# In-degree scaling moved into the layer-0 dense eviction, a reordered Vector convert/evict loop in `dense`, and K/V/Q table stores grouped into four pieces

A Trainium2 kernel in raw Bass, reviewed for correctness before it was run.

## The reference

~~~python
import numpy as np
import jax
import jax.numpy as jnp
def _softmax(x, axis=-1):
    return jax.nn.softmax(x, axis=axis)
def _gelu(x):
    return jax.nn.gelu(x, approximate=True)
def _silu(x):
    return jax.nn.silu(x)
def _sigmoid(x):
    return jax.nn.sigmoid(x)
def _layernorm(x, axis=-1, eps=1e-05):
    m = jnp.mean(x, axis=axis, keepdims=True)
    v = jnp.var(x, axis=axis, keepdims=True)
    return (x - m) / jnp.sqrt(v + eps)
def _scatter_add(tgt, idx, src, axis=0):
    return tgt.at[idx].add(src)
def _segment_sum(src, seg, n):
    return jax.ops.segment_sum(src, seg, n)
kernel_name = 'mk_gnn_resnorm_d4_gnn_r32_14f152'
def setup_inputs(seed: int=0):
    np.random.seed(seed)
    _w = jnp.asarray
    def _rec_inputs():
        import jax
        import jax.numpy as jnp
        _gk = jax.random.key(seed)
        x = -0.0001006 + 1 * jax.random.normal(jax.random.fold_in(_gk, 1), (3125, 96), jnp.float32)
        _s = jax.random.randint(jax.random.fold_in(_gk, 2), (50000,), 0, 3125, jnp.int32)
        _d = jax.random.randint(jax.random.fold_in(_gk, 3), (50000,), 0, 3125, jnp.int32)
        _loop = jnp.arange(3125, dtype=jnp.int32)
        src = jnp.concatenate([_s, _d, _loop])
        dst = jnp.concatenate([_d, _s, _loop])
        _o = jnp.argsort(dst, stable=True)
        src = src[_o]
        dst = dst[_o]
        edge_attr_96 = 5.93493e-05 + 1.00006 * jax.random.normal(jax.random.fold_in(_gk, 12), (103125, 96), jnp.float32)
        return (x, src, dst, edge_attr_96)
    x, src, dst, edge_attr_96 = _rec_inputs()
    def _L0_gnn_setup():
        import jax, jax.numpy as jnp
        import numpy as np
        N_NODES = 50000
        N_EDGES = 25000
        D = 96
        key = jax.random.key(seed)
        k_x, k_src, k_dst, k_ws, k_wn = jax.random.split(key, 5)
        x = jax.random.normal(k_x, (N_NODES, D), dtype=jnp.float32)
        src = jax.random.randint(k_src, (N_EDGES,), 0, N_NODES, dtype=jnp.int32)
        dst = jax.random.randint(k_dst, (N_EDGES,), 0, N_NODES, dtype=jnp.int32)
        W_self = jax.random.normal(k_ws, (D, D), dtype=jnp.float32) / np.sqrt(D)
        W_neigh = jax.random.normal(k_wn, (D, D), dtype=jnp.float32) / np.sqrt(D)
        b = jnp.zeros((D,), dtype=jnp.float32)
        return {'x': x, 'src': src, 'dst': dst, 'W_self': W_self, 'W_neigh': W_neigh, 'b': b}
    _L0_gnn_all = _L0_gnn_setup()
    _L0_gnn_in = {k: v for k, v in _L0_gnn_all.items() if k in ('W_self', 'W_neigh', 'b')}
    del _L0_gnn_all
    def _L1_gnn_setup():
        import jax, jax.numpy as jnp
        import numpy as np
        N_NODES = 50000
        N_EDGES = 25000
        IN_DIM = 96
        NUM_HEADS = 8
        HEAD_DIM = IN_DIM // NUM_HEADS
        key = jax.random.key(seed)
        ks = jax.random.split(key, 11)
        s = 1.0 / np.sqrt(IN_DIM)
        return {'x': jax.random.normal(ks[0], (N_NODES, IN_DIM), dtype=jnp.float32), 'edge_index': jax.random.randint(ks[1], (2, N_EDGES), 0, N_NODES, dtype=jnp.int64), 'edge_attr': jax.random.normal(ks[2], (N_EDGES, IN_DIM), dtype=jnp.float32), 'Wq': jax.random.normal(ks[3], (IN_DIM, IN_DIM), dtype=jnp.float32) * s, 'bq': jax.random.normal(ks[4], (IN_DIM,), dtype=jnp.float32) * s, 'Wk': jax.random.normal(ks[5], (IN_DIM, IN_DIM), dtype=jnp.float32) * s, 'bk': jax.random.normal(ks[6], (IN_DIM,), dtype=jnp.float32) * s, 'We': jax.random.normal(ks[7], (IN_DIM, IN_DIM), dtype=jnp.float32) * s, 'be': jax.random.normal(ks[8], (IN_DIM,), dtype=jnp.float32) * s, 'Wv': jax.random.normal(ks[9], (IN_DIM, IN_DIM), dtype=jnp.float32) * s, 'bv': jax.random.normal(ks[10], (IN_DIM,), dtype=jnp.float32) * s}
    _L1_gnn_all = _L1_gnn_setup()
    _L1_gnn_in = {k: v for k, v in _L1_gnn_all.items() if k in ('Wq', 'bq', 'Wk', 'bk', 'We', 'be', 'Wv', 'bv')}
    del _L1_gnn_all
    def _L2_gnn_setup():
        import jax, jax.numpy as jnp
        import numpy as np
        N_NODES = 50000
        N_EDGES = 25000
        IN_FEATS = 96
        OUT_FEATS = 96
        key = jax.random.key(seed)
        k1, k2, k3, k4, k5 = jax.random.split(key, 5)
        feat = jax.random.normal(k1, (N_NODES, IN_FEATS), dtype=jnp.float32)
        weight = jax.random.normal(k2, (IN_FEATS, OUT_FEATS), dtype=jnp.float32) * 0.05
        bias = jax.random.normal(k3, (OUT_FEATS,), dtype=jnp.float32) * 0.05
        src = jax.random.randint(k4, (N_EDGES,), 0, N_NODES, dtype=jnp.int64 if jax.config.jax_enable_x64 else jnp.int32)
        dst = jax.random.randint(k5, (N_EDGES,), 0, N_NODES, dtype=jnp.int64 if jax.config.jax_enable_x64 else jnp.int32)
        return {'feat': feat, 'weight': weight, 'bias': bias, 'src': src, 'dst': dst}
    _L2_gnn_all = _L2_gnn_setup()
    _L2_gnn_in = {k: v for k, v in _L2_gnn_all.items() if k in ('weight', 'bias')}
    del _L2_gnn_all
    def _L3_gnn_setup():
        import jax, jax.numpy as jnp
        import numpy as np
        N_NODES = 50000
        N_EDGES = 25000
        D_IN = 96
        D_OUT = 96
        key = jax.random.key(seed)
        k1, k2, k3, k4, k5, k6 = jax.random.split(key, 6)
        x = jax.random.normal(k1, (N_NODES, D_IN), dtype=jnp.float32)
        edge_index = jax.random.randint(k2, (2, N_EDGES), 0, N_NODES, dtype=jnp.int32)
        W_lin = jax.random.normal(k3, (D_OUT, D_IN), dtype=jnp.float32) * 0.1
        b_lin = jax.random.normal(k4, (D_OUT,), dtype=jnp.float32) * 0.1
        W_root = jax.random.normal(k5, (D_OUT, D_IN), dtype=jnp.float32) * 0.1
        b_root = jax.random.normal(k6, (D_OUT,), dtype=jnp.float32) * 0.1
        return {'x': x, 'edge_index': edge_index, 'W_lin': W_lin, 'b_lin': b_lin, 'W_root': W_root, 'b_root': b_root}
    _L3_gnn_all = _L3_gnn_setup()
    _L3_gnn_in = {k: v for k, v in _L3_gnn_all.items() if k in ('W_lin', 'b_lin', 'W_root', 'b_root')}
    del _L3_gnn_all
    return {'x': x, 'src': src, 'dst': dst, 'edge_attr_96': edge_attr_96, 'L0_gnn_W_self': _L0_gnn_in['W_self'], 'L0_gnn_W_neigh': _L0_gnn_in['W_neigh'], 'L0_gnn_b': _L0_gnn_in['b'], 'L1_gnn_Wq': _L1_gnn_in['Wq'], 'L1_gnn_bq': _L1_gnn_in['bq'], 'L1_gnn_Wk': _L1_gnn_in['Wk'], 'L1_gnn_bk': _L1_gnn_in['bk'], 'L1_gnn_We': _L1_gnn_in['We'], 'L1_gnn_be': _L1_gnn_in['be'], 'L1_gnn_Wv': _L1_gnn_in['Wv'], 'L1_gnn_bv': _L1_gnn_in['bv'], 'L2_gnn_weight': _L2_gnn_in['weight'], 'L2_gnn_bias': _L2_gnn_in['bias'], 'L3_gnn_W_lin': _L3_gnn_in['W_lin'], 'L3_gnn_b_lin': _L3_gnn_in['b_lin'], 'L3_gnn_W_root': _L3_gnn_in['W_root'], 'L3_gnn_b_root': _L3_gnn_in['b_root']}
def reference(x, src, dst, edge_attr_96, L0_gnn_W_self, L0_gnn_W_neigh, L0_gnn_b, L1_gnn_Wq, L1_gnn_bq, L1_gnn_Wk, L1_gnn_bk, L1_gnn_We, L1_gnn_be, L1_gnn_Wv, L1_gnn_bv, L2_gnn_weight, L2_gnn_bias, L3_gnn_W_lin, L3_gnn_b_lin, L3_gnn_W_root, L3_gnn_b_root):
    import jax
    import jax.numpy as jnp
    def _L0_gnn_ref(x, src, dst, W_self, W_neigh, b):
        import jax, jax.numpy as jnp
        import numpy as np
        N_NODES = 50000
        N_EDGES = 25000
        D = 96
        n = x.shape[0]
        msg = x[src]
        neigh_sum = jax.ops.segment_sum(msg, dst, num_segments=n)
        deg = jax.ops.segment_sum(jnp.ones(src.shape, x.dtype), dst, num_segments=n)
        h_neigh = neigh_sum / jnp.maximum(deg, 1.0)[:, None]
        return x @ W_self + h_neigh @ W_neigh + b
    def _L1_gnn_ref(x, edge_index, edge_attr, Wq, bq, Wk, bk, We, be, Wv, bv):
        import jax, jax.numpy as jnp
        import numpy as np
        N_NODES = 50000
        N_EDGES = 25000
        IN_DIM = 96
        NUM_HEADS = 8
        HEAD_DIM = IN_DIM // NUM_HEADS
        N = x.shape[0]
        H, D = (NUM_HEADS, HEAD_DIM)
        Q_h = (x @ Wq + bq).reshape(N, H, D)
        K_h = (x @ Wk + bk).reshape(N, H, D)
        V_h = (x @ Wv + bv).reshape(N, H, D)
        E = (edge_attr @ We + be).reshape(-1, H, D)
        src_idx = edge_index[0]
        dst_idx = edge_index[1]
        src = K_h[src_idx]
        dest = Q_h[dst_idx]
        score = src * dest / jnp.sqrt(jnp.asarray(D, x.dtype))
        score = score * E
        score = jnp.exp(jnp.clip(score.sum(-1, keepdims=True), -5.0, 5.0))
        msg = V_h[src_idx] * score
        wV = jax.ops.segment_sum(msg, dst_idx, num_segments=N)
        Z = jax.ops.segment_sum(score, dst_idx, num_segments=N)
        h_out = wV / (Z + 1e-06)
        return h_out.reshape(N, H * D)
    def _L2_gnn_ref(feat, weight, bias, src, dst):
        import jax, jax.numpy as jnp
        import numpy as np
        N_NODES = 50000
        N_EDGES = 25000
        IN_FEATS = 96
        OUT_FEATS = 96
        N = feat.shape[0]
        ones = jnp.ones(src.shape, dtype=feat.dtype)
        out_deg = jnp.clip(jax.ops.segment_sum(ones, src, num_segments=N), 1.0)
        in_deg = jnp.clip(jax.ops.segment_sum(ones, dst, num_segments=N), 1.0)
        feat_n = feat * (out_deg ** (-0.5))[:, None]
        agg = jax.ops.segment_sum(feat_n[src], dst, num_segments=N)
        rst = agg @ weight
        rst = rst * (in_deg ** (-0.5))[:, None]
        return rst + bias
    def _L3_gnn_ref(x, edge_index, W_lin, b_lin, W_root, b_root):
        import jax, jax.numpy as jnp
        import numpy as np
        N_NODES = 50000
        N_EDGES = 25000
        D_IN = 96
        D_OUT = 96
        src, dst = (edge_index[0], edge_index[1])
        n = x.shape[0]
        deg = jax.ops.segment_sum(jnp.ones(src.shape[0], dtype=x.dtype), dst, num_segments=n)
        dinv = jax.lax.rsqrt(jnp.maximum(deg, 1.0))
        norm = dinv[src] * dinv[dst]
        h = x @ W_lin.T + b_lin
        msgs = h[src] * norm[:, None]
        agg = jax.ops.segment_sum(msgs, dst, num_segments=n)
        out = agg + x @ W_root.T + b_root
        return jax.nn.relu(out)
    edge_index = jnp.stack([src, dst])
    x = _layernorm(x + _L0_gnn_ref(x, src, dst, L0_gnn_W_self, L0_gnn_W_neigh, L0_gnn_b), axis=-1)
    x = _layernorm(x + _L1_gnn_ref(x, edge_index, edge_attr_96, L1_gnn_Wq, L1_gnn_bq, L1_gnn_Wk, L1_gnn_bk, L1_gnn_We, L1_gnn_be, L1_gnn_Wv, L1_gnn_bv), axis=-1)
    x = _layernorm(x + _L2_gnn_ref(x, L2_gnn_weight, L2_gnn_bias, src, dst), axis=-1)
    x = _layernorm(x + _L3_gnn_ref(x, edge_index, L3_gnn_W_lin, L3_gnn_b_lin, L3_gnn_W_root, L3_gnn_b_root), axis=-1)
    return x
_drawn_inputs = setup_inputs
def setup_inputs(seed=0):
    import zlib
    import numpy as np
    out = dict(_drawn_inputs(seed))
    spreads = {'L0_gnn_b': (0.0, 0.1)}
    factors = {}
    for name, (base, spread) in spreads.items():
        noise = np.random.default_rng([zlib.crc32(name.encode()), seed]).standard_normal(out[name].shape)
        drawn = base * np.exp(spread * noise) if base else spread * noise
        out[name] = jnp.asarray(drawn.astype(out[name].dtype))
    for name, factor in factors.items():
        out[name] = (out[name] * factor).astype(out[name].dtype)
    return out
~~~

## The kernel before

This version passed the check below.

Parts that the change does not touch are left out, as marked.

~~~python
import concourse.bass as bass
from concourse import mybir
from contextlib import ExitStack
def residual_gnn_kernel(nc, x_in, src_in, dst_in, ea_in, w_self, w_neigh, w_kvq, w_edge, w_gcn, w_lin_root, out, n_nodes, n_edges):
    fp32, bf16, i32 = mybir.dt.float32, mybir.dt.bfloat16, mybir.dt.int32
    fp16, u8 = mybir.dt.float16, mybir.dt.uint8
    ALU, ACT, AX = mybir.AluOpType, mybir.ActivationFunctionType, mybir.AxisListType.X
    P = 128
    D = 96
    H = 8
    HD = D // H
    NB = x_in.shape[0] // P
    NR = NB * P
    NT = src_in.shape[1]
    G = 5
    CG = 6
    CT = G * CG
    C = NT // CT
    HT = CT // 2
    KV_RING = 3
    USED0 = KV_RING + 1
    QSCALE = float(HD) ** -0.5
    PAD_DST = 1 << 20
    LAST_BASE = NR - P
    PASSES_MAX = (n_nodes - 1) // P + 1
    NH = (n_nodes + P - 1) // P
    SW = 16
    BT = 3
    BC = NT // BT
    NP = NB // 2
    KEYS = NH * SW
    ACT_H = 15
    ctx = ExitStack()
    with ctx:
        def sb(name, shape, dt=fp32):
            return ctx.enter_context(nc.sbuf_tensor(name, shape, dt))
        def pb(name, shape, dt=fp32):
            return ctx.enter_context(nc.psum_tensor(name, shape, dt))
        def sem(name):
            return ctx.enter_context(nc.semaphore(name))
        kv_tab = nc.dram_tensor("kv_tab", [NR, 2 * D], fp32, kind="Internal").ap()
        q_tab = nc.dram_tensor("q_tab", [NR, 3 * D], bf16, kind="Internal").ap()
        t2_tab = nc.dram_tensor("t2_tab", [NR, D], fp32, kind="Internal").ap()
        t3_tab = nc.dram_tensor("t3_tab", [NR, D], fp32, kind="Internal").ap()
        WA = D + 1
        WT = D + H
        sums = {0: nc.dram_tensor("sum0", [NR, WA], fp32, kind="Internal").ap(),
                1: nc.dram_tensor("sum1", [NR, WT], fp32, kind="Internal").ap(),
                2: nc.dram_tensor("sum2", [NR, WA], fp32, kind="Internal").ap(),
                3: nc.dram_tensor("sum3", [NR, WA], fp32, kind="Internal").ap()}
        tables = {0: x_in, 2: t2_tab, 3: t3_tab}
        def rows(ap):
            return ap.rearrange("(b p) d -> p b d", p=P)
        ident = sb("ident", [P, P])
# ... lines 55 to 96 left out
        MID, LOW, HIGH, ONE = 0, D, 2 * D, 3 * D
# ... lines 98 to 108 left out
        prod = carve(2 * G * D).rearrange("p (u n) -> p u n", u=2)
        r3 = area[:, (KV_RING * 2 * D + 2 * P) * G:][:, 0:NB * D].rearrange("p (b d) -> p b d", d=D)
        block_b = area[:, 0:NH * P].bitcast(bf16).rearrange("p (u h n) -> p u h n", u=2, h=NH)
        BR = 4
        key_oh = area[:, 0:BR * BT * KEYS // 2].bitcast(bf16).rearrange("p (u t n) -> p u t n", u=BR, t=BT)
        lo_oh = area[:, BR * BT * KEYS // 2:][:, 0:BR * BT * P].bitcast(bf16).rearrange("p (u n t) -> p u n t", u=BR, n=P)
        carry_oh = area[:, BR * BT * (KEYS // 2 + P):][:, 0:NH * BC // 2].bitcast(bf16).rearrange("p (h c) -> p h c", h=NH)
        w_self_t = sb("w_self_t", [D + 1, D])
        w_neigh_t = sb("w_neigh_t", [D, D])
        w_kvq_t = sb("w_kvq_t", [D + 1, 3 * D])
        w_edge_t = sb("w_edge_t", [D + 1, D])
        w_gcn_t = sb("w_gcn_t", [D + 1, D])
        w_lr_t = sb("w_lr_t", [D + 1, 2 * D])
        xs = sb("xs", [P, 2, 4, D])
        xT = sb("xT", [D + 1, 2, 4 * P])
        bn = sb("bn", [P, NB, 6])
        idx = sb("idx", [P, 2, HT], i32)
        oh_b = sb("oh_b", [P, 2, G, P], bf16)
        ohT = sb("ohT", [P, 2, G, P], bf16)
        q_land = sb("q_land", [P, 3 * D], bf16)
        q_win = sb("q_win", [P, 3 * D], bf16)
        sc = sb("sc", [P, 2, G * H])
        msg = sb("msg", [P, 2, G, WT])
        flush = sb("flush", [P, WT])
        lo_f = dst_f
        oh_hi = sb("oh_hi", [P, 2, G, NB], bf16)
        bank = [pb(f"bank{i}", [P, 512]) for i in range(8)]
        E_ps = [bank[0], bank[1]]
# ... lines 137 to 161 left out
        class Agg:
            def __init__(self, k):
# ... lines 164 to 172 left out
                self.go = sem(n + "table_ready")
                self.step = sem(n + "dve_step")
        L = {k: Agg(k) for k in range(4)}
        A = L[1]
        A.q_ready, A.qwin = sem("L1_q_loaded"), sem("L1_q_window")
        A.ea_ready = [sem(f"L1_ea_ready{i}") for i in range(KV_RING)]
        A.e_done, A.ohT_ps, A.ohT_sb, A.q_done = sem("L1_e"), sem("L1_ohT_ps"), sem("L1_ohT_sb"), sem("L1_q")
        A.oh32, A.t1, A.t2, A.red, A.sc, A.exp, A.seg = (sem("L1_oh32"), sem("L1_t1"), sem("L1_t2"), sem("L1_red"),
                                                         sem("L1_scores"), sem("L1_exp"), sem("L1_segment"))
        n_go, n_staged, n_tr, n_xT = sem("node_input"), sem("node_staged"), sem("node_transposed"), sem("node_xT")
        n_mm, n_ev, n_step = sem("node_product"), sem("node_evicted"), sem("node_dve_step")
        n_ea, n_bn, n_split = sem("node_evicted_act"), sem("node_statistics"), sem("node_split_step")
        s_kv_stored, s_q_stored = sem("kv_rows_stored"), sem("q_rows_stored")
        s_pool_split, d_free = sem("pool_split_step"), sem("dense_area_free")
        s_norm_in, s_norm = sem("norm_input"), sem("norm_act_done")
        NL = 14
        sums_half = [sem("sums1_first_half"), sem("sums1_second_half")]
        d_tail, s_scaled = sem("dense_residual"), sem("edge_sums_scaled")
        SPLIT = 4
        s_sqrt_in, s_sqrt = sem("sqrt_input"), sem("sqrt_done")
        s_t2, s_t3, s_final = sem("t2_ready"), sem("t3_ready"), sem("final_ready")
        s_stored = sem("stored")
        s_waited = sem("waited")
        sums_whole = [sem(f"sums{k}_whole") for k in range(4)]
        sums_loaded = [sem(f"sums{k}_loaded") for k in range(4)]
        def passes(eng):
            eng.wait_ge(s_base, 1)
            span = eng.value_load(span_i[0:1, 0:1], min_val=0, max_val=n_nodes - 1)
            return eng.snap(span // P + 1, min_val=1, max_val=PASSES_MAX)
        def load_bad(eng):
            eng.wait_ge(s_bad, 1)
            return eng.value_load(bad_i[0:1, 0:1], min_val=0, max_val=1)
        def load_firsts(eng, c):
            return nc.values_load_multi_w_load_instructions(first_i[0:1, bass.ds(c, BR)], engines=[eng.engine],
                                                            min_val=0, max_val=n_nodes)[1]
        def wait_alone(eng, s, value):
            eng.wait_ge(s, value)
            eng.sem_inc(s_waited, 1)
        @block.sync
        def _(sp):
            sp.dma_start(dst_all[:, :], dst_in).then_inc(s_in_e, 16)
            sp.dma_start(src_all[:, :], src_in).then_inc(s_in_e, 16)
            sp.dma_start(xa[:, :, :], rows(x_in)).then_inc(s_in_x, 16)
            for t, w in ((w_self_t, w_self), (w_neigh_t, w_neigh), (w_kvq_t, w_kvq), (w_edge_t, w_edge),
                         (w_gcn_t, w_gcn), (w_lr_t, w_lin_root)):
                sp.dma_start(t[:, :], w).then_inc(s_in_w, 16)
            sp.wait_ge(s_zeros, 1)
            for k in range(4):
                w = sums[k].shape[1]
                sp.dma_start(sums[k].rearrange("(p b) d -> p (b d)", p=P),
                             agg[:, :, :].rearrange("p b d -> p (b d)")[:, 0:NB * w]).then_inc(s_zeroed, 16)
            npass = passes(sp)
            def load_idx(a, it, c, h):
                sp.wait_ge(a.used, it * CG + h * (CG // 2) + 1)
                sp.dma_start(idx[:, h, :], src_in[:, bass.ds(c * CT + h * HT, HT)]).then_inc(a.idx_ready[h], 16)
            def aggregate(k):
                a = L[k]
# ... lines 230 to 234 left out
            def attention():
                a = A
                sp.wait_ge(a.go, 1)
                with sp.Fori(0, npass) as p:
                    wait_alone(sp, a.pass_ready, p + 1)
                    with sp.Fori(0, C) as c:
# ... lines 241 to 243 left out
                        sp.wait_ge(a.qwin, it + 1)
                        sp.dma_start(q_land[:, :], q_tab[bass.ds(b, P), :]).then_inc(a.q_ready, 16)
                        for g in range(CG):
                            if g == CG // 2:
                                load_idx(a, it, c, 1)
                            sp.wait_ge(a.e_done, it * CG + g + 1)
                            sp.dma_start(ea[0:D, g % KV_RING, :],
                                         ea_in[:, bass.ds(c * (CT * P) + g * (G * P), G * P)]
                                         ).then_inc(a.ea_ready[g % KV_RING], 16)
            def load_sums(k, w):
                sp.wait_ge(sums_whole[k], 1)
                sp.dma_start(agg[:, :, 0:w], rows(sums[k])).then_inc(sums_loaded[k], 16)
            bad = load_bad(sp)
            with sp.If(bad):
                aggregate(0)
                load_sums(0, WA)
            with sp.Fori(0, NP) as i:
                sp.wait_ge(n_ea, i + 3)
                sp.dma_start(rows(kv_tab)[:, bass.ds(i * 2, 2), :], kv_new[:, bass.ds(i * 2, 2), :]).then_inc(s_kv_stored, 16)
                sp.wait_ge(n_split, i * SPLIT + SPLIT)
                sp.dma_start(rows(q_tab)[:, bass.ds(i * 2, 2), :],
                             parts[:, bass.ds(i * 2, 2), 0:3 * D]).then_inc(s_q_stored, 16)
            sp.wait_ge(s_q_stored, 16 * NP)
            attention()
            sp.wait_ge(sums_whole[1], 1)
            for half in (slice(0, NP), slice(NP, NB)):
                sp.dma_start(agg[:, half, 0:WT], rows(sums[1])[:, half, :]).then_inc(sums_half[half.start // NP], 16)
            with sp.If(bad):
                sp.wait_ge(s_t2, 1)
                sp.dma_start(rows(t2_tab), ya[:, :, :]).then_inc(s_tab2, 16)
                sp.wait_ge(s_tab2, 16)
                sp.sem_inc(L[2].go, 1)
                aggregate(2)
                load_sums(2, WA)
            with sp.If(bad):
                sp.wait_ge(s_t3, 1)
                sp.dma_start(rows(t3_tab), ya[:, :, :]).then_inc(s_tab3, 16)
                sp.wait_ge(s_tab3, 16)
                sp.sem_inc(L[3].go, 1)
                aggregate(3)
                load_sums(3, WA)
# ... lines 285 to 292 left out
        def _(pool):
            nc.gpsimd.memset(ident[:, :], 0.0).then_inc(s_pool, 1)
            nc.gpsimd.iota(iota_i[:, :], [[1, P]], base=0, channel_multiplier=0).then_inc(s_pool, 1)
            nc.gpsimd.iota(key_i[:, :], [[1, KEYS]], base=0, channel_multiplier=0).then_inc(s_pool, 1)
            pool.wait_ge(s_pool, 1)
            nc.gpsimd.affine_select(out=ident[:, :], in_=ident[:, :], compare_op=ALU.not_equal, fill=1.0, base=0,
                                    pattern=[[-1, P]], channel_multiplier=1).then_inc(s_ident, 1)
            nc.gpsimd.memset(counts[:, :, :].rearrange("p h n -> p (h n)").bitcast(i32), 0).then_inc(b_clear, 1)
            pool.wait_ge(s_in_x, 16)
            nc.gpsimd.tensor_copy(parts[:, :, HIGH:HIGH + D], xa[:, :, :]).then_inc(s_pool_split, 1)
            pool.wait_ge(s_pool_split, 1)
            nc.gpsimd.tensor_tensor(ya[:, :, :], xa[:, :, :], parts[:, :, HIGH:HIGH + D],
                                    ALU.subtract).then_inc(s_pool_split, 1)
            pool.wait_ge(s_pool_split, 2)
            nc.gpsimd.tensor_copy(parts[:, :, MID:MID + D], ya[:, :, :]).then_inc(s_pool_split, 1)
            pool.wait_ge(s_pool_split, 3)
            nc.gpsimd.tensor_tensor(parts[:, :, LOW:LOW + D], ya[:, :, :], parts[:, :, MID:MID + D],
                                    ALU.subtract).then_inc(s_pool_split, 1)
            npass = passes(pool)
            def add_window(a, k, w, b, n):
                pool.wait_ge(a.flush_ready, n + 1)
                pool.dma_start(sums[k][bass.ds(b, P), :], flush[:, 0:w], accum_op=ALU.add).then_inc(a.flushed, 16)
            def run(k, table, w_row, w_sum):
                a = L[k]
                if k == 1:
                    pool.wait_ge(s_kv_stored, 16 * NP)
                else:
                    pool.wait_ge(a.go, 2 if k else 1)
                with pool.Fori(0, npass) as p:
                    wait_alone(pool, a.pass_ready, p + 1)
                    with pool.Fori(0, C) as c:
                        it = pool.snap(p * C + c)
                        for g in range(CG):
                            h = g // (CG // 2)
                            if g % (CG // 2) == 0:
                                pool.wait_ge(a.idx_ready[h], (it + 1) * 16)
                            wait_alone(pool, a.used, it * CG + g + 2)
                            for j in range(G):
                                col = (g % (CG // 2)) * G + j
                                pool.indirect_dma_start(
                                    kv[:, g % KV_RING, j, 0:w_row], None, table,
                                    bass.IndirectOffsetOnAxis(ap=idx[:, h, col:col + 1], axis=0)
                                    ).then_inc(a.gathered[g % KV_RING], 16)
# ... lines 336 to 339 left out
                    add_window(a, k, w_sum, b, p * (C + 1) + C)
                pool.wait_ge(a.flushed, npass * (16 * (C + 1)))
                nc.gpsimd.sem_inc(sums_whole[k], 1)
            pool.wait_ge(s_zeroed, 64)
            bad = load_bad(pool)
            with pool.If(bad):
# ... lines 346 to 352 left out
        def _(act):
# ... lines 354 to 356 left out
            def write_window(c, u, first):
                    act.wait_ge(b_mm, c + BR + 1)
                    act.wait_ge(b_wr, c + BR)
                    nc.scalar.copy(counts[:, :, bass.ds(first, SW)],
                                   bank[u][:, 0:KEYS].rearrange("p (h n) -> p h n", n=SW)).then_inc(b_wr, 1)
            with act.Fori(0, BC // BR) as i:
                firsts = load_firsts(act, i * BR)
                for w in range(BR):
                    write_window(i * BR + w, w, firsts[w])
            firsts = load_firsts(act, BC // BR * BR)
            for w in range(BC % BR):
                write_window(BC // BR * BR + w, w, firsts[w])
            def dense(m):
                def convert(b, u):
                    act.wait_ge(d_mm, b + (m * NH + 1))
                    nc.scalar.copy(block_b[:, u, 0:ACT_H, :], counts[:, 0:ACT_H, bass.ds(b * P, P)]).then_inc(d_ca, 1)
                def evict(b, u):
                    act.wait_ge(d_mm, b + (m * NH + 3))
                    if m == 0:
                        nc.scalar.copy(agg[:, bass.ds(b, 1), 0:WA].rearrange("p o d -> p (o d)"),
                                       N_o[u][:, HIGH:HIGH + WA]).then_inc(d_ea, 1)
                    else:
                        nc.scalar.activation(agg[:, bass.ds(b, 1), 0:D].rearrange("p o d -> p (o d)"),
                                             N_o[u][:, HIGH:HIGH + D], ACT.Copy,
                                             scale=dinv_in[:, bass.ds(b, 1)]).then_inc(d_ea, 1)
                act.wait_ge(d_free, m + 1)
                convert(0, 0)
                with act.Fori(0, NH // 2) as i:
                    for u in range(2):
                        convert(i * 2 + (u + 1), 1 - u)
                        evict(i * 2 + u, u)
                evict(NH - 1, 0)
            npass = passes(act)
            def node(m, ins, out2=None):
                def stage(i, u):
                    act.wait_ge(n_tr, i + (m * NP + 1))
                    for k, src in enumerate(ins):
                        last = nc.scalar.copy(xs[:, u, 2 * k:2 * k + 2, :], src[:, bass.ds(i * 2, 2), 0:D])
                    last.then_inc(n_staged, 1)
                def copy_transposes(i, u):
                    act.wait_ge(n_tr, i + (m * NP + 3))
                    act.wait_ge(n_mm, i + (m * NP + 1))
                    w = 2 * len(ins) * P
                    nc.scalar.copy(xT[0:D, u, 0:w], N_t[u][0:D, 0:w]).then_inc(n_xT, 1)
                def evict(i, u):
                    if out2 is not None:
                        act.wait_ge(n_mm, i + (m * NP + 3))
                        w = out2.shape[2]
                        nc.scalar.copy(out2[:, bass.ds(i * 2, 2), :],
                                       N_2[u][:, 0:2 * w].rearrange("p (q d) -> p q d", q=2)).then_inc(n_ea, 1)
                act.wait_ge(n_go, m + 1)
                stage(0, 0)
                stage(1, 1)
# ... lines 410 to 426 left out
            def normalise():
                root(stat[:, 2, :])
                norms[0] += 1
                act.wait_ge(s_norm_in, norms[0])
                for b in range(NL, NB):
                    last = nc.scalar.activation(xa[:, b, :], ya[:, b, :], ACT.Identity, bias=stat[:, 1, b:b + 1],
                                                scale=stat[:, 3, b:b + 1])
                last.then_inc(s_norm, 1)
            dense(0)
            bad = load_bad(act)
            root(dinv_in[:, :])
            node(0, [xa, agg])
            normalise()
            node(1, [xa], kv_new)
            a = A
            nc.scalar.preload_act_table(ACT.Exp)
            act.wait_ge(s_kv_stored, 16 * NP)
            nc.scalar.copy(ea[D:D + 1, :, :].rearrange("p r n -> p (r n)"),
                           ones[D:D + 1, 0:1].broadcast_to([1, KV_RING * G * P])).then_inc(a.go, 1)
            with act.Fori(0, npass) as p:
                with act.Fori(0, C) as c:
                    it = act.snap(p * C + c)
                    act.wait_ge(a.q_ready, (it + 1) * 16)
                    act.wait_ge(a.q_done, it * CG + 2)
                    nc.scalar.copy(q_win[:, :], q_land[:, :]).then_inc(a.qwin, 1)
                    for g in range(CG):
                        u, n = g % 2, it * CG + g
                        act.wait_ge(a.ohT_ps, n + 3)
                        act.wait_ge(a.q_done, n + 1)
                        nc.scalar.copy(ohT[:, u, :, :].rearrange("p g n -> p (g n)"), T_ps[u][:, 0:G * P]).then_inc(a.ohT_sb, 1)
                        act.wait_ge(a.seg, n + 1)
                        nc.scalar.copy(oh[:, u, :, :].rearrange("p g n -> p (g n)"),
                                       oh_b[:, u, :, :].rearrange("p g n -> p (g n)")).then_inc(a.oh32, 1)
                        act.wait_ge(a.sc, n + 1)
# ... lines 461 to 463 left out
                    act.wait_ge(a.flushed, (p * (C + 1) + c + 1) * 16)
                    nc.scalar.copy(flush[:, 0:WT], acc[:, 0:WT]).then_inc(a.flush_ready, 1)
            root(dinv_out[:, :])
            normalise()
# ... lines 468 to 480 left out
        def _(pe):
# ... lines 482 to 490 left out
            pe.wait_ge(s_prep, 15)
            nc.tensor.matmul(bank[4][:, 0:BC], ones[0:1, :], first_f[0:1, :], start=True, stop=True).then_inc(s_prep_pe, 1)
            def window(c, w):
                bank_w = bank[w % BR][:, 0:KEYS]
# ... lines 495 to 500 left out
                nc.tensor.matmul(bank_w.rearrange("p (h n) -> p h n", n=SW)[:, :, 0],
                                 lo_oh[:, before // 2, :, (before % 2) * BT + BT - 1],
                                 carry_oh[:, :, bass.ds(c, 1)].rearrange("p h o -> p (h o)"),
                                 start=False, stop=True, skip_group_check=True).then_inc(b_mm, 1)
            with pe.Fori(0, BC // (2 * BR)) as i:
                for w in range(2 * BR):
# ... lines 507 to 509 left out
            def dense(m):
                if m == 0:
                    pe.wait_ge(s_pool_split, 4)
                pe.wait_ge(d_go, m + 1)
                def product(b, u):
# ... lines 515 to 552 left out
            def node(m, products):
# ... lines 554 to 560 left out
                def product(i, u):
                    pe.wait_ge(n_xT, i + (m * NP + 3))
                    pe.wait_ge(n_ev, i + (m * NP + 1))
                    if len(products) == 2:
                        pe.wait_ge(n_ea, i + (m // 2 * NP + 1))
                    for terms, o in zip(products, (N_o, N_2)):
                        for q in range(2):
# ... lines 568 to 572 left out
                    last.then_inc(n_mm, 1)
                pe.wait_ge(n_go, m + 1)
                transposes(0, 0)
                with pe.Fori(0, NP // 2) as i:
# ... lines 577 to 580 left out
            dense(0)
            pe.wait_ge(s_degsum, 1)
            nc.tensor.matmul(bank[4][0:1, 0:1], degsum[:, :], ones[:, 0:1], start=True, stop=True).then_inc(s_total, 1)
            bad = load_bad(pe)
            with pe.If(bad):
# ... lines 586 to 642 left out
        def _(dve):
# ... lines 644 to 650 left out
            V = nc.vector
            V.memset(agg[:, :, :], 0.0).then_inc(s_zeros, 1)
            for s_ in (n_tr, n_xT, n_mm, n_ev, n_ea):
                V.sem_inc(s_, 2)
# ... lines 655 to 742 left out
            def split(src, rest, st):
                st(V.tensor_copy(parts[:, :, HIGH:HIGH + D], src))
                st(V.tensor_tensor(rest, src, parts[:, :, HIGH:HIGH + D], ALU.subtract))
                st(V.tensor_copy(parts[:, :, MID:MID + D], rest))
                st(V.tensor_tensor(parts[:, :, LOW:LOW + D], rest, parts[:, :, MID:MID + D], ALU.subtract))
            def dense(m, src=None, tail=None):
                def convert(b, u):
                    dve.wait_ge(d_mm, b + (m * NH + 1))
                    V.tensor_copy(block_b[:, u, ACT_H:NH, :], counts[:, ACT_H:NH, bass.ds(b * P, P)]).then_inc(d_cv, 1)
                def evict(b, u):
                    n = b + m * NH
                    row = agg[:, bass.ds(b, 1), 0:D].rearrange("p o d -> p (o d)")
                    dve.wait_ge(d_mm, n + 3)
                    dve.wait_ge(d_ea, n + 1)
                    scale = dinv_in[:, bass.ds(b, 1)] if m else 1.0
                    V.scalar_tensor_tensor(out=row, in0=N_o[u][:, MID:MID + D], scalar=scale, in1=row,
                                           op0=ALU.mult, op1=ALU.add).then_inc(d_st, 1)
                    dve.wait_ge(d_st, n + 1)
                    V.scalar_tensor_tensor(out=row, in0=N_o[u][:, LOW:LOW + D], scalar=scale, in1=row,
                                           op0=ALU.mult, op1=ALU.add).then_inc(d_ev, 1)
                    if tail:
                        tail(b, n)
                V.sem_inc(d_free, 1)
                convert(0, 0)
                if src is not None:
                    st = Steps(d_parts)
                    split(src, agg[:, :, 0:D], st)
                    st(V.memset(agg[:, NH:NB, :], 0.0))
                V.sem_inc(d_go, 1)
                with dve.Fori(0, NH // 2) as i:
                    for u in range(2):
                        convert(i * 2 + (u + 1), 1 - u)
                        evict(i * 2 + u, u)
                evict(NH - 1, 0)
                dve.wait_ge(d_ev, (m + 1) * NH + 2)
            def out_degrees():
                st = Steps(deg_step)
                st(V.tensor_scalar(slot[:, :], slot0[:, :], float(n_nodes), float(PAD_DST), ALU.is_ge, ALU.mult))
                st(V.tensor_tensor(slot[:, :], slot[:, :], src_all[:, :], ALU.add))
                V.sem_inc(s_deg_oh, 1)
                V.sem_inc(s_deg_mm, 2)
                with dve.Fori(0, NT // (2 * G)) as i:
                    for u in range(2):
                        dve.wait_ge(s_deg_mm, i * 2 + u + 1)
                        onehot(oh_b[:, u, :, :], P, lo_f, (i * 2 + u) * G)
                        onehot(oh_hi[:, u, :, :], NB, slot, (i * 2 + u) * G).then_inc(s_deg_oh, 1)
                dve.wait_ge(s_deg_mm, NT // G + 2)
                st(V.tensor_scalar(outdeg[:, :], bank[7][:, 0:NB], 1.0, None, ALU.max))
            npass = passes(dve)
            def start_pass_state(k):
# ... lines 793 to 832 left out
            norms = [0]
            def layer_norm(y, dst, dst_ready=None):
                even, odd = bn[:, :, 1], bn[:, :, 4]
                st(V.tensor_tensor(stat[:, 1, :], even, odd, ALU.subtract))
# ... lines 837 to 840 left out
                roots[0] += 1
                V.tensor_scalar(stat[:, 2, :], stat[:, 1, :], 1.0 / D, 1e-5, ALU.mult, ALU.add).then_inc(s_sqrt_in, 1)
                st(V.tensor_tensor(stat[:, 0, :], even, odd, ALU.add))
                st(V.tensor_scalar(stat[:, 0, :], stat[:, 0, :], 0.5, None, ALU.mult))
# ... lines 845 to 855 left out
                else:
                    st(ins)
                    norms[0] += 1
                    dve.wait_ge(s_norm, norms[0])
            def node(m, evict):
                with dve.Fori(0, NP // 2) as i:
                    for u in range(2):
# ... lines 863 to 868 left out
            def residual(m):
                def evict(i, ps):
                    V.tensor_tensor(ya[:, bass.ds(i * 2, 2), :], xa[:, bass.ds(i * 2, 2), :], pair(ps),
                                    ALU.add).then_inc(n_ev, 1)
# ... lines 873 to 879 left out
            def split_pairs(m, high, rest):
                def evict(i, ps):
                    two = bass.ds(i * 2, 2)
                    left = agg[:, two, 0:D]
                    n = i * SPLIT + m // 2 * NP * SPLIT
                    high(two, ps, parts[:, two, HIGH:HIGH + D], n)
                    dve.wait_ge(n_split, n + 2)
                    rest(two, ps, parts[:, two, HIGH:HIGH + D], left).then_inc(n_ev, 1)
                    dve.wait_ge(n_ev, i + (m * NP + 3))
                    V.tensor_copy(parts[:, two, MID:MID + D], left).then_inc(n_split, 1)
                    dve.wait_ge(n_split, n + 3)
                    V.tensor_tensor(parts[:, two, LOW:LOW + D], left, parts[:, two, MID:MID + D],
                                    ALU.subtract).then_inc(n_split, 1)
                node(m, evict)
                dve.wait_ge(n_split, (m // 2 + 1) * NP * SPLIT)
            st = Steps(n_step)
            def blk(t, b, w=D):
                return t[:, bass.ds(b, 1), 0:w].rearrange("p o d -> p (o d)")
            def wide(t):
                return t.unsqueeze(2).broadcast_to([P, NB, D])
            def scaled_edge_sums(k):
                aggregate(k)
                dve.wait_ge(sums_loaded[k], 16)
                V.tensor_tensor(agg[:, :, 0:D], agg[:, :, 0:D], wide(dinv_in[:, :]), ALU.mult).then_inc(s_scaled, 1)
                dve.wait_ge(s_scaled, k - 1)
            dve.wait_ge(s_zeroed, 64)
            st(V.memset(agg[:, NH:NB, :], 0.0))
            st(V.memset(parts[:, :, ONE:ONE + 1], 1.0))
            dense(0)
            V.reduce_sum(degsum[:, :], agg[:, :, D:WA].rearrange("p b o -> p (b o)"), AX).then_inc(s_degsum, 1)
            dve.wait_ge(s_total, 1)
            st(V.tensor_scalar(bad_f[:, :], bank[4][0:1, 0:1], float(n_edges), None, ALU.not_equal))
            V.tensor_copy(bad_i[:, :], bad_f[:, :]).then_inc(s_bad, 1)
            bad = load_bad(dve)
            with dve.If(bad):
                aggregate(0)
                dve.wait_ge(sums_loaded[0], 16)
            st(V.tensor_scalar(indeg[:, :], agg[:, :, D:WA].rearrange("p b o -> p (b o)"), 1.0, None, ALU.max))
            root(V.tensor_copy(dinv_in[:, :], indeg[:, :]))
            st(V.reciprocal(dinv_in[:, :], dinv_in[:, :]))
            st(V.reciprocal(stat[:, 0, :], indeg[:, :]))
            dve.wait_ge(s_in_x, 16)
            dve.wait_ge(s_pool_split, 4)
            V.tensor_tensor(agg[:, :, 0:D], agg[:, :, 0:D], wide(stat[:, 0, :]), ALU.mult).then_inc(n_go, 1)
            residual(0)
            layer_norm(ya[:, :, :], xa[:, :, :])
            V.sem_inc(n_go, 1)
            def query_high(two, ps, to, n):
                V.tensor_scalar(to, pair(ps), QSCALE, None, ALU.mult).then_inc(n_split, 2)
            split_pairs(1, query_high, lambda two, ps, to, left: V.scalar_tensor_tensor(
                out=left, in0=pair(ps), scalar=QSCALE, in1=to, op0=ALU.mult, op1=ALU.subtract))
            a = A
            start_pass_state(1)
            dve.wait_ge(s_kv_stored, 16 * NP)
            def scores(it, g):
                u, r, n = g % 2, g % KV_RING, it * CG + g
                dve.wait_ge(a.e_done, n + KV_RING + 1)
                dve.wait_ge(a.gathered[r], (it * 2 + g // KV_RING + 1) * (16 * G))
                pr = prod[:, u, :].rearrange("p (g d) -> p g d", g=G)
                V.tensor_tensor(pr, kv[:, r, :, 0:D], E_ps[u][:, 0:G * D].rearrange("p (g d) -> p g d", g=G),
                                ALU.mult).then_inc(a.t1, 1)
            def reduce_scores(it, g):
                u, n = g % 2, it * CG + g
                dve.wait_ge(a.q_done, n + 3)
                dve.wait_ge(a.t1, n + 3)
                V.tensor_tensor(prod[:, u, :], prod[:, u, :], Q_ps[u][:, 0:G * D], ALU.mult).then_inc(a.t2, 1)
                dve.wait_ge(a.t2, n + 3)
                V.tensor_reduce(sc[:, u, :], prod[:, u, :].rearrange("p (s d) -> p s d", d=HD), AX,
                                ALU.add).then_inc(a.red, 1)
                dve.wait_ge(a.red, n + 1)
                V.tensor_scalar(sc[:, u, :], sc[:, u, :], -5.0, 5.0, ALU.max, ALU.min).then_inc(a.sc, 1)
            def messages(it, g):
                u, r, n = g % 2, g % KV_RING, it * CG + g
                dve.wait_ge(a.exp, n + 1)
                w = msg[:, u, :, D:WT].unsqueeze(3).broadcast_to([P, G, H, HD])
                V.tensor_tensor(msg[:, u, :, 0:D].rearrange("p g (h d) -> p g h d", h=H),
                                kv[:, r, :, D:2 * D].rearrange("p g (h d) -> p g h d", h=H), w,
                                ALU.mult).then_inc(a.used, 1)
            def slots(it, c, g):
                n = it * CG + g
# ... lines 960 to 962 left out
            PIECES = 3
            SLICE = -(-n_nodes // (C * PIECES))
            def out_degree_piece(p, c, k):
                V.tensor_reduce(outpart[:, :], counts[:, :, bass.ds(c * (PIECES * SLICE) + k * SLICE, SLICE)], AX,
                                ALU.add).then_inc(s_outdeg, 1)
                dve.wait_ge(s_outdeg, p * (2 * PIECES * C + 1) + c * (2 * PIECES) + (2 * k + 2))
                V.tensor_tensor(outdeg[:, 0:NH], outdeg[:, 0:NH], outpart[:, :], ALU.add).then_inc(s_outdeg, 1)
            with dve.Fori(0, npass) as p:
                open_pass(1, p)
# ... lines 972 to 1001 left out
            layer_norm(ya[:, :, :], xa[:, :, :])
            V.tensor_tensor(ya[:, :, :], xa[:, :, :], wide(dinv_out[:, :]), ALU.mult).then_inc(s_t2, 1)
            dve.wait_ge(s_t2, 1)
            with dve.If(bad):
# ... lines 1006 to 1012 left out
            def linear_high(two, ps, to, n):
                V.tensor_tensor(ya[:, two, :], pair(ps), dinv_in[:, two].unsqueeze(2).broadcast_to([P, 2, D]),
                                ALU.mult).then_inc(n_split, 1)
                dve.wait_ge(n_split, n + 1)
                V.tensor_copy(to, ya[:, two, :]).then_inc(n_split, 1)
            split_pairs(3, linear_high,
                        lambda two, ps, to, left: V.tensor_tensor(left, ya[:, two, :], to, ALU.subtract))
            st(V.memset(agg[:, NH:NB, :], 0.0))
            dve.wait_ge(n_ea, 2 * NP + 2)
            V.sem_inc(s_t3, 1)
            def residual3(b, n, dense_row=True):
                t = (n - 2 * NH) * 3
                row = blk(ya, b)
                if dense_row:
                    dve.wait_ge(d_ev, n + 3)
                V.tensor_tensor(row, blk(agg, b), blk(r3, b), ALU.add).then_inc(d_tail, 1)
                dve.wait_ge(d_tail, t + 1)
                V.scalar_tensor_tensor(out=row, in0=row, scalar=0.0, in1=blk(xa, b), op0=ALU.max,
                                       op1=ALU.add).then_inc(d_tail, 1)
                dve.wait_ge(d_tail, t + 2)
                V.bn_stats(bn[:, bass.ds(b, 1), :].rearrange("p o n -> p (o n)"), row).then_inc(d_tail, 1)
            with dve.If(bad):
                scaled_edge_sums(3)
                for b in range(NH):
                    residual3(b, 2 * NH + b, dense_row=False)
            with dve.Else():
                dense(2, tail=residual3)
            dve.wait_ge(d_tail, 3 * NH)
            layer_norm(ya[:, :, :], xa[:, :, :], s_final)
def kernel(x, src, dst, edge_attr_96, L0_gnn_W_self, L0_gnn_W_neigh, L0_gnn_b, L1_gnn_Wq, L1_gnn_bq, L1_gnn_Wk, L1_gnn_bk,
# ... lines 1043 to 1048 left out
    P, NR, NT, E, N = 128, 26 * 128, 810, 103125, 3125
    A = np.asarray
# ... lines 1051 to 1075 left out
    args = [nc.dram_tensor(n, list(a.shape), mb.dt.from_np(a.dtype), kind="ExternalInput").ap() for n, a in arrays.items()]
    out = nc.dram_tensor("out", [N, 96], mb.dt.float32, kind="ExternalOutput").ap()
# ... lines 1078 to 1081 left out
~~~

## The change

The change shortens the path around the layer-0 dense aggregation. The Vector engine takes the in-degree from PSUM block by block, and the Scalar and Vector evictions apply its reciprocal directly, so the later full-width multiply over `agg` disappears and the node phase can start earlier. The Vector loop in `dense` converts two blocks ahead, through a `step` helper that evicts block b and refills its slot with block b+2. The 13 small K/V and 13 small Q table stores become four larger DMAs each.

~~~diff
--- before.py
+++ after.py
@@ -27,8 +27,9 @@
     SW = 16
     BT = 3
     BC = NT // BT
     NP = NB // 2
+    PIECES_KVQ = [(0, 5), (5, 9), (9, 12), (12, NP)]
     KEYS = NH * SW
     ACT_H = 15
     ctx = ExitStack()
     with ctx:
@@ -120,8 +121,9 @@
         w_gcn_t = sb("w_gcn_t", [D + 1, D])
         w_lr_t = sb("w_lr_t", [D + 1, 2 * D])
         xs = sb("xs", [P, 2, 4, D])
         xT = sb("xT", [D + 1, 2, 4 * P])
+        degree = sb("degree", [P, NB])
         bn = sb("bn", [P, NB, 6])
         idx = sb("idx", [P, 2, HT], i32)
         oh_b = sb("oh_b", [P, 2, G, P], bf16)
         ohT = sb("ohT", [P, 2, G, P], bf16)
@@ -186,8 +188,9 @@
         s_pool_split, d_free = sem("pool_split_step"), sem("dense_area_free")
         s_norm_in, s_norm = sem("norm_input"), sem("norm_act_done")
         NL = 14
         sums_half = [sem("sums1_first_half"), sem("sums1_second_half")]
+        d_deg = sem("in_degree_step")
         d_tail, s_scaled = sem("dense_residual"), sem("edge_sums_scaled")
         SPLIT = 4
         s_sqrt_in, s_sqrt = sem("sqrt_input"), sem("sqrt_done")
         s_t2, s_t3, s_final = sem("t2_ready"), sem("t3_ready"), sem("final_ready")
@@ -256,15 +259,14 @@
             bad = load_bad(sp)
             with sp.If(bad):
                 aggregate(0)
                 load_sums(0, WA)
-            with sp.Fori(0, NP) as i:
-                sp.wait_ge(n_ea, i + 3)
-                sp.dma_start(rows(kv_tab)[:, bass.ds(i * 2, 2), :], kv_new[:, bass.ds(i * 2, 2), :]).then_inc(s_kv_stored, 16)
-                sp.wait_ge(n_split, i * SPLIT + SPLIT)
-                sp.dma_start(rows(q_tab)[:, bass.ds(i * 2, 2), :],
-                             parts[:, bass.ds(i * 2, 2), 0:3 * D]).then_inc(s_q_stored, 16)
-            sp.wait_ge(s_q_stored, 16 * NP)
+            for a, b in PIECES_KVQ:
+                sp.wait_ge(n_ea, b + 2)
+                sp.dma_start(rows(kv_tab)[:, 2 * a:2 * b, :], kv_new[:, 2 * a:2 * b, :]).then_inc(s_kv_stored, 16)
+                sp.wait_ge(n_split, b * SPLIT)
+                sp.dma_start(rows(q_tab)[:, 2 * a:2 * b, :], parts[:, 2 * a:2 * b, 0:3 * D]).then_inc(s_q_stored, 16)
+            sp.wait_ge(s_q_stored, 16 * len(PIECES_KVQ))
             attention()
             sp.wait_ge(sums_whole[1], 1)
             for half in (slice(0, NP), slice(NP, NB)):
                 sp.dma_start(agg[:, half, 0:WT], rows(sums[1])[:, half, :]).then_inc(sums_half[half.start // NP], 16)
@@ -314,9 +316,9 @@
                 pool.dma_start(sums[k][bass.ds(b, P), :], flush[:, 0:w], accum_op=ALU.add).then_inc(a.flushed, 16)
             def run(k, table, w_row, w_sum):
                 a = L[k]
                 if k == 1:
-                    pool.wait_ge(s_kv_stored, 16 * NP)
+                    pool.wait_ge(s_kv_stored, 16 * len(PIECES_KVQ))
                 else:
                     pool.wait_ge(a.go, 2 if k else 1)
                 with pool.Fori(0, npass) as p:
                     wait_alone(pool, a.pass_ready, p + 1)
@@ -372,14 +374,12 @@
                     nc.scalar.copy(block_b[:, u, 0:ACT_H, :], counts[:, 0:ACT_H, bass.ds(b * P, P)]).then_inc(d_ca, 1)
                 def evict(b, u):
                     act.wait_ge(d_mm, b + (m * NH + 3))
                     if m == 0:
-                        nc.scalar.copy(agg[:, bass.ds(b, 1), 0:WA].rearrange("p o d -> p (o d)"),
-                                       N_o[u][:, HIGH:HIGH + WA]).then_inc(d_ea, 1)
-                    else:
-                        nc.scalar.activation(agg[:, bass.ds(b, 1), 0:D].rearrange("p o d -> p (o d)"),
-                                             N_o[u][:, HIGH:HIGH + D], ACT.Copy,
-                                             scale=dinv_in[:, bass.ds(b, 1)]).then_inc(d_ea, 1)
+                        act.wait_ge(d_deg, b * 2 + 2)
+                    nc.scalar.activation(agg[:, bass.ds(b, 1), 0:D].rearrange("p o d -> p (o d)"),
+                                         N_o[u][:, HIGH:HIGH + D], ACT.Copy,
+                                         scale=dinv_in[:, bass.ds(b, 1)]).then_inc(d_ea, 1)
                 act.wait_ge(d_free, m + 1)
                 convert(0, 0)
                 with act.Fori(0, NH // 2) as i:
                     for u in range(2):
@@ -439,9 +439,9 @@
             normalise()
             node(1, [xa], kv_new)
             a = A
             nc.scalar.preload_act_table(ACT.Exp)
-            act.wait_ge(s_kv_stored, 16 * NP)
+            act.wait_ge(s_kv_stored, 16 * len(PIECES_KVQ))
             nc.scalar.copy(ea[D:D + 1, :, :].rearrange("p r n -> p (r n)"),
                            ones[D:D + 1, 0:1].broadcast_to([1, KV_RING * G * P])).then_inc(a.go, 1)
             with act.Fori(0, npass) as p:
                 with act.Fori(0, C) as c:
@@ -752,29 +752,41 @@
                 def evict(b, u):
                     n = b + m * NH
                     row = agg[:, bass.ds(b, 1), 0:D].rearrange("p o d -> p (o d)")
                     dve.wait_ge(d_mm, n + 3)
+                    if m == 0:
+                        deg, inverse = indeg[:, bass.ds(b, 1)], dinv_in[:, bass.ds(b, 1)]
+                        V.tensor_copy(degree[:, bass.ds(b, 1)], N_o[u][:, ONE:ONE + 1])
+                        V.tensor_scalar(deg, N_o[u][:, ONE:ONE + 1], 1.0, None, ALU.max).then_inc(d_deg, 1)
+                        dve.wait_ge(d_deg, b * 2 + 1)
+                        V.reciprocal(inverse, deg).then_inc(d_deg, 1)
+                        dve.wait_ge(d_deg, b * 2 + 2)
                     dve.wait_ge(d_ea, n + 1)
-                    scale = dinv_in[:, bass.ds(b, 1)] if m else 1.0
+                    scale = dinv_in[:, bass.ds(b, 1)]
                     V.scalar_tensor_tensor(out=row, in0=N_o[u][:, MID:MID + D], scalar=scale, in1=row,
                                            op0=ALU.mult, op1=ALU.add).then_inc(d_st, 1)
                     dve.wait_ge(d_st, n + 1)
                     V.scalar_tensor_tensor(out=row, in0=N_o[u][:, LOW:LOW + D], scalar=scale, in1=row,
                                            op0=ALU.mult, op1=ALU.add).then_inc(d_ev, 1)
+                def step(b, u, more=True):
+                    evict(b, u)
+                    if more:
+                        convert(b + 2, u)
                     if tail:
-                        tail(b, n)
+                        tail(b, b + m * NH)
                 V.sem_inc(d_free, 1)
-                convert(0, 0)
+                for b in range(2):
+                    convert(b, b)
                 if src is not None:
                     st = Steps(d_parts)
                     split(src, agg[:, :, 0:D], st)
                     st(V.memset(agg[:, NH:NB, :], 0.0))
                 V.sem_inc(d_go, 1)
-                with dve.Fori(0, NH // 2) as i:
+                with dve.Fori(0, NH // 2 - 1) as i:
                     for u in range(2):
-                        convert(i * 2 + (u + 1), 1 - u)
-                        evict(i * 2 + u, u)
-                evict(NH - 1, 0)
+                        step(i * 2 + u, u)
+                for b in range(NH - 3, NH):
+                    step(b, (b + 1) % 2, b + 2 < NH)
                 dve.wait_ge(d_ev, (m + 1) * NH + 2)
             def out_degrees():
                 st = Steps(deg_step)
                 st(V.tensor_scalar(slot[:, :], slot0[:, :], float(n_nodes), float(PAD_DST), ALU.is_ge, ALU.mult))
@@ -900,28 +912,34 @@
             def scaled_edge_sums(k):
                 aggregate(k)
                 dve.wait_ge(sums_loaded[k], 16)
                 V.tensor_tensor(agg[:, :, 0:D], agg[:, :, 0:D], wide(dinv_in[:, :]), ALU.mult).then_inc(s_scaled, 1)
-                dve.wait_ge(s_scaled, k - 1)
+                dve.wait_ge(s_scaled, k + 2)
             dve.wait_ge(s_zeroed, 64)
             st(V.memset(agg[:, NH:NB, :], 0.0))
             st(V.memset(parts[:, :, ONE:ONE + 1], 1.0))
+            st(V.memset(indeg[:, NH:NB], 1.0))
             dense(0)
-            V.reduce_sum(degsum[:, :], agg[:, :, D:WA].rearrange("p b o -> p (b o)"), AX).then_inc(s_degsum, 1)
+            V.reduce_sum(degsum[:, :], degree[:, 0:NH], AX).then_inc(s_degsum, 1)
             dve.wait_ge(s_total, 1)
             st(V.tensor_scalar(bad_f[:, :], bank[4][0:1, 0:1], float(n_edges), None, ALU.not_equal))
             V.tensor_copy(bad_i[:, :], bad_f[:, :]).then_inc(s_bad, 1)
             bad = load_bad(dve)
             with dve.If(bad):
                 aggregate(0)
                 dve.wait_ge(sums_loaded[0], 16)
-            st(V.tensor_scalar(indeg[:, :], agg[:, :, D:WA].rearrange("p b o -> p (b o)"), 1.0, None, ALU.max))
+                V.tensor_scalar(indeg[:, :], agg[:, :, D:WA].rearrange("p b o -> p (b o)"), 1.0, None,
+                                ALU.max).then_inc(s_scaled, 1)
+                dve.wait_ge(s_scaled, 1)
+                V.reciprocal(stat[:, 0, :], indeg[:, :]).then_inc(s_scaled, 1)
+                dve.wait_ge(s_scaled, 2)
+                V.tensor_tensor(agg[:, :, 0:D], agg[:, :, 0:D], wide(stat[:, 0, :]), ALU.mult).then_inc(s_scaled, 1)
+                dve.wait_ge(s_scaled, 3)
+            dve.wait_ge(s_in_x, 16)
+            dve.wait_ge(s_pool_split, 4)
+            V.sem_inc(n_go, 1)
             root(V.tensor_copy(dinv_in[:, :], indeg[:, :]))
             st(V.reciprocal(dinv_in[:, :], dinv_in[:, :]))
-            st(V.reciprocal(stat[:, 0, :], indeg[:, :]))
-            dve.wait_ge(s_in_x, 16)
-            dve.wait_ge(s_pool_split, 4)
-            V.tensor_tensor(agg[:, :, 0:D], agg[:, :, 0:D], wide(stat[:, 0, :]), ALU.mult).then_inc(n_go, 1)
             residual(0)
             layer_norm(ya[:, :, :], xa[:, :, :])
             V.sem_inc(n_go, 1)
             def query_high(two, ps, to, n):
@@ -929,9 +947,9 @@
             split_pairs(1, query_high, lambda two, ps, to, left: V.scalar_tensor_tensor(
                 out=left, in0=pair(ps), scalar=QSCALE, in1=to, op0=ALU.mult, op1=ALU.subtract))
             a = A
             start_pass_state(1)
-            dve.wait_ge(s_kv_stored, 16 * NP)
+            dve.wait_ge(s_kv_stored, 16 * len(PIECES_KVQ))
             def scores(it, g):
                 u, r, n = g % 2, g % KV_RING, it * CG + g
                 dve.wait_ge(a.e_done, n + KV_RING + 1)
                 dve.wait_ge(a.gathered[r], (it * 2 + g // KV_RING + 1) * (16 * G))
~~~

## The check

The check is the build for the chip, then a run in the instruction-level simulator with its race detector on. The run must end, and the outputs must be finite and agree with the reference within bounds. The ways it can end:

A. it passes
B. a data race: two accesses to the same memory (SBUF, PSUM or DRAM) that nothing orders, a PSUM bank conflict among them
C. a semaphore race: a wait that different increments can meet, or an increment or clear that is not ordered with a wait and can change what the wait sees
D. deadlock or hang: instructions wait on each other for ever, whether the build finds the cycle, the simulator stops, or the run times out
E. NaN or inf turns up in an output or on the way
F. wrong values: finite, but they differ from the reference by more than the check allows
G. a read of memory that was never written or still holds another tile's data, or an access out of bounds
H. the build refuses the kernel: no space, an operand or instruction that the hardware rules do not allow, or a check of the builder such as low-precision accumulation
I. the chip stops the program with an error

## The review, before the run

Sizes used: n_nodes = 3125, so NH = 25, NB = 26 and NP = 13.

**Vector loop of `dense` (least trusted).** `block_b` and `N_o` are two-deep rings indexed by `u`. The Scalar engine is unchanged: `evict(i * 2 + u, u)` for b = 0..23, then `evict(NH - 1, 0)`. Block b therefore lives in slot b % 2, and block 24 in slot 0. The old Vector loop used the same mapping, so the Tensor engine must too.

The new loop `with dve.Fori(0, NH // 2 - 1) as i` runs 11 trips and covers b = 0..21 with u = b % 2. The tail is `for b in range(NH - 3, NH): step(b, (b + 1) % 2, b + 2 < NH)`. It gives b = 22 → u = 1, 23 → 0, 24 → 1. All three parities are inverted.

Consequences at b = 22:
- `evict(22, 1)` waits `d_mm >= 25`. With the initial 2, that means product 22 is complete. It then reads `N_o[1]`, the target of product 23.
- From the wait totals, of the Vector engine's work product 23 needs only eviction 21 and convert 23, both finished in step 21. It may start right behind product 22. Nothing orders its PSUM writes with the Vector reads of the ONE, MID and LOW columns.
- These are two engines on one bank and quadrant. The Trainium skill, "PSUM — Partial Sum Buffer", calls that a collision the hardware does not arbitrate.
- `convert(24, 1)` waits `d_mm >= 25`, again only product 22. It overwrites `block_b[:, 1, ACT_H:NH, :]`, which product 23 is reading.

At b = 23, `evict(23, 0)` reads `N_o[0]`. Product 24 may be writing that bank once eviction 22 has raised `d_ev`.

Even without the race the dense values are wrong. Rows of blocks 22 to 24 get the HIGH part of one product and the MID, LOW and degree of another. Product 24 multiplies by a stale Vector half of `block_b[0]`. The counts of `d_cv`, `d_ev`, `d_st` and `d_deg` do not depend on `u`, so no wait starves and the fault does not become a hang.

**In-degree chain, b ≤ 21: safe.** `d_deg` rises by 2 per block. The Vector engine waits 2b+1 before `reciprocal` and 2b+2 after it. Scalar waits `d_deg, b * 2 + 2` before using `dinv_in` as scale. Vector waits `d_ea, n + 1` before the MID and LOW reads. The two engines therefore take turns on the bank. The `degree` copy has no increment, but the next Vector instruction's awaited increment covers it.

**Early converts: safe.** `convert(1, 1)` now precedes the split. It needs `d_mm >= m * NH + 2`, already met, and Scalar already converted block 1 straight after `d_free`.

**`indeg` and `dinv_in`: safe.** Column 25 of `indeg` is set by `st(V.memset(indeg[:, NH:NB], 1.0))`. `root(V.tensor_copy(dinv_in...))` follows the wait on all `d_ea`, so Scalar's scale reads are over. `degsum` reads only the 25 written columns.

**`n_go`: safe.** The `sem_inc` follows the `d_ev` wait for all 25 evictions, and `n_go` still gets one increment at this point.

**`s_scaled`: safe.** The bad-edge branch adds 3, so `k + 2` gives 4 and 5 for layers 2 and 3.

**Piecewise stores: safe.** The pieces cover 0..13 without a gap. `n_ea >= b + 2` and `n_split >= b * SPLIT` are the old waits for the last pair of each piece. All visible waits now use `16 * len(PIECES_KVQ)` = 64.

**Space and rules: low risk.** `degree` adds 104 bytes per partition, and there is one more semaphore. No new operand form looks illegal.

The three peeled steps leave unordered accesses to `N_o` and `block_b`. The race detector should report those before any comparison of outputs.

Chances: A 2%, B 78%, C 2%, D 2%, E 1%, F 11%, G 2%, H 1%, I 1%.

Forecast: B.

## The result

The version failed with a data race.

~~~text
PsumBankConflict: PSUM bank conflict (core 0): PE WRITE(bank3) and the earlier DVE READ(bank3) both use PSUM bank 3, partitions 0-31, and nothing orders them: the earlier instruction is DVE instruction #1149 and engine PE is only synchronized with DVE instructions through #1147. Two engines may not access one 2048-byte PSUM bank within the same 32-partition quadrant at the same time, reads included and whether or not their bytes overlap (here partitions 0-127 on DVE and 0-127 on PE): the bank is one single-ported RAM per partition and the hardware does not arbitrate. On trn2 the NEFF runs to completion and NRT reports TRAINIUM_NC_ERROR_TYPE_PSUM_COLLISION (NRT_EXEC_COMPLETED_WITH_ERR, code 1004), a colliding read can return corrupted data and a colliding Activation or DVE write is mostly dropped; measured for every pairing of a PE write, an Activation read or write and a DVE read or write in one block, clean across quadrants and across banks. Order the two with a semaphore wait, or put them on different banks. (neuron-cc's scheduler fences such pairs, in a pass concourse does not run; Tile serializes the accesses to each PSUM bank.)
Prior Instruction I-3860 : DVE TensorScalarPtr out=[dt.float32@indeg_set+22:[[26, 128], [1, 1]]] in=[dt.float32@bank3_set+288:[[512, 128], [1, 1]], 1] op0=AluOpType.max reverse0=False op1=AluOpType.bypass reverse1=False apply_transpose=False is_tensor_scalar_addr=False is_scalar_tensor_tensor=False is_tensor_tensor_scan=False negate_second_output=False  update:S[in_degree_step]++1
Current Instruction I-2273 :  PE Matmult wait:S[dense_evicted]>=R[PE_tmp_2268] out=[dt.float32@bank3_set:[[512, 128], [1, 289]]] in=[dt.bfloat16@parts_set:[[7540, 128], [1, 289]], dt.bfloat16@area_set+3200:[[14976, 128], [1, 128]]] start_tensor_calc=True stop_tensor_calc=False tile_size=(128, 128) tile_position=(0, 0) 
~~~

## The repair

A later version passed the same check. Against the failing version:

~~~diff
--- before.py
+++ after.py
@@ -779,19 +779,19 @@
                 if src is not None:
                     st = Steps(d_parts)
                     split(src, agg[:, :, 0:D], st)
                     st(V.memset(agg[:, NH:NB, :], 0.0))
                 V.sem_inc(d_go, 1)
                 with dve.Fori(0, NH // 2 - 1) as i:
                     for u in range(2):
                         step(i * 2 + u, u)
                 for b in range(NH - 3, NH):
-                    step(b, (b + 1) % 2, b + 2 < NH)
+                    step(b, b % 2, b + 2 < NH)
                 dve.wait_ge(d_ev, (m + 1) * NH + 2)
             def out_degrees():
                 st = Steps(deg_step)
                 st(V.tensor_scalar(slot[:, :], slot0[:, :], float(n_nodes), float(PAD_DST), ALU.is_ge, ALU.mult))
                 st(V.tensor_tensor(slot[:, :], slot[:, :], src_all[:, :], ALU.add))
                 V.sem_inc(s_deg_oh, 1)
                 V.sem_inc(s_deg_mm, 2)
                 with dve.Fori(0, NT // (2 * G)) as i:
                     for u in range(2):
~~~

## Why

The fault is the tail of the Vector loop in `dense`:

`for b in range(NH - 3, NH):`
`step(b, (b + 1) % 2, b + 2 < NH)`

NH is 25, so the tail covers blocks 22, 23 and 24. The loop before it, `with dve.Fori(0, NH // 2 - 1) as i`, makes 11 trips. It calls `step(i * 2 + u, u)` for blocks 0 to 21, each with slot b % 2. The Scalar engine still runs `evict(i * 2 + u, u)` and then `evict(NH - 1, 0)`, which is also slot b % 2. The tail gives 22 → 1, 23 → 0 and 24 → 1, so every parity is inverted.

The message fits block 22. The earlier instruction is the `max` that writes `indeg_set+22`, which is `deg` for b = 22. It reads `bank3_set+288`, and 288 is `ONE` = 3 · 96. With u = 1 this makes bank 3 `N_o[1]`.

The later instruction is a matmul that writes columns 0 to 288 of bank 3. Its other operand is `area_set+3200` in bf16. One slot of `block_b` is NH · P = 25 · 128 = 3200 elements, so it reads slot 1 and belongs to an odd product.

Product 21 is already over, because `evict(22, 1)` follows product 22 through `dve.wait_ge(d_mm, n + 3)`, that is 25. The writer is therefore product 23.

The events run as follows:
1. Step 21 evicts block 21 from `N_o[1]` and raises `d_ev`. It then runs `convert(23, 1)`.
2. The Vector engine no longer holds product 23 back from writing `N_o[1]`. Its printed wait is on `dense_evicted`, and the tool says the Tensor engine is synchronized with the Vector engine only through #1147.
3. Step 22 reads the degree from `N_o[1]` at #1149, when it should read `N_o[0]`. Product 23 does not wait for that read.

If only datapath instructions are numbered, #1147 is `convert(23, 1)` and #1148 is the copy into `degree`. The Tensor engine's wait lines are left out above, so this numbering is an inference.

The repair changes one expression, `(b + 1) % 2` to `b % 2`. Block 22 is then read from `N_o[0]`, which product 22 filled. The next writer of that bank is product 24, which must follow eviction 22. `convert(24, 0)` refills the slot that product 22 has finished reading.

This is a cure. Each engine again uses the same bank and the same operand slot for a block, and no wait was added to quiet the detector. The other printed lines of the repair are unchanged context. The degree chain, the `s_scaled` counts and the four-piece stores were left as they were, and the version with them passed. The printed `s_scaled` waits serve the `bad` path, and nothing printed shows that the run took it.

Some further consequences come from the code but were not run. `convert(24, 1)` would overwrite slot 1 while product 23 may be reading it. Product 24 would use a slot 0 whose Vector part still belongs to block 22. The dense results for blocks 22 to 24 would mix products. The run stopped at the first conflict, so the evidence does not show these or the size of any error.

## On a chip

Yes. By the Trainium skill, "PSUM — Partial Sum Buffer", a Tensor write that overlaps a Vector read in one bank and quadrant raises `PSUM_COLLISION`, and the read mostly returns wrong data. Apart from timing, the Vector code reads blocks 22 to 24 from the wrong bank and converts block 24 into the wrong operand slot, so their dense sums would be wrong even if no accesses overlapped (not run).

## The review in hindsight

The review was right, and it named the instruction pair. The deciding step was to enumerate the peeled tail with real numbers, "It gives b = 22 → u = 1, 23 → 0, 24 → 1", and to set that against the Scalar engine's unchanged `evict(i * 2 + u, u)` and `evict(NH - 1, 0)`.

It then asked what product 23 waits for from the Vector engine: "product 23 needs only eviction 21 and convert 23". The tool's "only synchronized with DVE instructions through #1147" agrees with this. The review listed the `ONE` column among the unordered reads, and that is the read reported.

It chose between a race and a hang by noting that the semaphore counts do not depend on `u`. It chose between a race and wrong values by noting that the detector speaks before outputs are compared.

The Tensor engine's slot mapping was inferred from the old Vector loop, since those lines are left out. The operand at `area_set+3200` beside bank 3 agrees with it. No real flaw stands out.

## What to carry to other kernels

When a rewritten loop peels its last iterations, write out the slot index of every peeled step and compare it with the loop body and with each other engine that shares the ring. Semaphore counts that do not depend on the slot still balance when the parity is wrong, so correct counts do not show that the engines use the same bank. In PSUM, a reader on the wrong half of a two-bank ring can meet the next product's writes, and the waits meant for the right half need not order the two.
